# A change to a kernel

A Trainium2 kernel in raw Bass. Each change is traced through the code before it is run; then its result is given, and at the end why.

## The inputs

From the reference program:

~~~python
kernel_name = 'mk_perceiver_d1_seqx_r2_2ac3cc'
~~~

The reference program's inputs, by name, type and shape:

~~~text
x: float32 [8, 64, 512]
ctx_1024: float32 [8, 512, 512]
L0_xattn_Wq: float32 [512, 512]
L0_xattn_bq: float32 [512]
L0_xattn_Wk: float32 [512, 512]
L0_xattn_bk: float32 [512]
L0_xattn_Wv: float32 [512, 512]
L0_xattn_bv: float32 [512]
L0_xattn_Wo: float32 [512, 512]
L0_xattn_bo: float32 [512]
L0_attn_w_qkv: float32 [512, 1536]
L0_attn_proj_matrix: float32 [16, 32, 128]
L0_attn_w_out: float32 [512, 512]
L0_attn_b_out: float32 [512]
L0_ffn_gate_w: float32 [16, 512]
L0_ffn_Wg: float32 [16, 1024, 512]
L0_ffn_Wu: float32 [16, 1024, 512]
L0_ffn_Wd: float32 [16, 512, 1024]
L0_ffn_Ws_g: float32 [1024, 512]
L0_ffn_Ws_u: float32 [1024, 512]
L0_ffn_Ws_d: float32 [512, 1024]
~~~

## The kernel

This version passes the check below. Parts that the changes do not touch are left out, as marked.

~~~python
from contextlib import ExitStack
import numpy as np
import concourse.bass as bass
from concourse import mybir
F32 = mybir.dt.float32
F32R = mybir.dt.float32r
U32 = mybir.dt.uint32
ALU = mybir.AluOpType
ACT = mybir.ActivationFunctionType
AX = mybir.AxisListType
P = 128
B, L, S, D = 8, 64, 512, 512
H, HD, FEAT = 16, 32, 128
E, CAP, FF = 16, 8, 1024
TOK = B * L
NT = TOK // P
KT = D // P
NS = S // P
NF = FF // P
# ... lines 20 to 26 stand in the diff
def perceiver_block(nc, x_d, ctx_d, wq_d, bq_d, wk_d, bk_d, wv_d, bv_d, wo_d, bo_d, wqkv_d, proj_d,
                    wout_d, bout_d, gate_d, wg_d, wu_d, wd_d, wsg_d, wsu_d, wsd_d, out_d):
    main = ExitStack()
    with main:
        def sb(stack, name, shape, dt=F32):
            return stack.enter_context(nc.sbuf_tensor(name, shape, dt))
        def sem(name):
            return main.enter_context(nc.semaphore(name))
        x = sb(main, "x", [P, NT, D])
        xn_hi = sb(main, "xn_hi", [P, KT, TOK], F32R)
        ident = sb(main, "ident", [P, P])
        iota_p = sb(main, "iota_p", [P, 1])
        head_mask = sb(main, "head_mask", [P, 2])
        ones = sb(main, "ones", [P, P])
        stats = sb(main, "stats", [P, NT, 6])
        mean_var = sb(main, "mean_var", [P, NT, 2])
        var_eps = sb(main, "var_eps", [P, NT])
# ... lines 44 to 49 stand in the diff
        w_o = sb(cross, "w_o", [P, KT, D])
        bo_rows = sb(cross, "bo_rows", [P, D])
        q_T = sb(cross, "q_T", [P, KT, TOK])
        wk_hi = sb(cross, "wk_hi", [P, KT, D], F32R)
        wk_lo = sb(cross, "wk_lo", [P, KT, D], F32R)
        wv_hi = sb(cross, "wv_hi", [P, KT, D], F32R)
        wv_lo = sb(cross, "wv_lo", [P, KT, D], F32R)
# ... lines 57 to 62 left out
        first = ExitStack()
# ... lines 64 to 74 left out
        xn_lo_cross = sb(cross, "xn_lo_cross", [P, KT, TOK], F32R)
        wq_hi = sb(cross, "wq_hi", [P, KT, D], F32R)
        cross.close()
        xn_cross, wk_raw = probs[:, 0:KT], probs[:, KT:2 * KT]
        wq_raw, wv_raw = o_T, v_s
        linear = ExitStack()
        kl_halves = sb(linear, "kl_halves", [P, KT, 2, TOK], F32R)
        k_feat0 = sb(linear, "k_feat0", [P, NT, HPT * FEAT])
        first = ExitStack()
        xn_lo = sb(first, "xn_lo", [P, KT, TOK], F32R)
        first.close()
# ... lines 86 to 96 stand in the diff
        xn_lin = sb(first, "xn_lin", [P, NT, D])
# ... lines 98 to 110 stand in the diff
        q_feat = sb(linear, "q_feat", [P, H, TOK])
        first = ExitStack()
        wqkv_lo = sb(first, "wqkv_lo", [P, KT, 3 * D], F32R)
        first.close()
        kv = sb(linear, "kv", [P, NT, H, 2 * KVW])
        linear.close()
        early.close()
        proj_parts = (proj_hi, proj_lo)
# ... lines 119 to 125 left out
        first = ExitStack()
        eo_slot = sb(first, "eo_slot", [P, B, D])
        first.close()
        first = ExitStack()
# ... lines 130 to 136 left out
        first = ExitStack()
# ... lines 138 to 158 left out
        first = ExitStack()
# ... lines 160 to 169 left out
        first = ExitStack()
# ... lines 171 to 177 left out
        w_g0 = sb(moe, "w_g0", [P, KT, FF])
# ... lines 179 to 192 left out
        ps = main.enter_context(nc.psum_tensor("ps", [P, 8, BANK], F32))
        def bank(n):
            return ps[:, n, :]
        x_in, wq_in, wv_in, bias_in = (sem(f"{n}_in") for n in ("x", "wq", "wv", "bias"))
        wk_in = [sem(f"wk_in{dt}") for dt in range(KT)]
        ctx0_in = [sem(f"ctx0_in{dt}") for dt in range(KT)]
        ctx_in, wqkv_in, wo_in, wout_in, rows_in = (sem(f"{n}_in") for n in ("ctx", "wqkv", "wo", "wout", "rows"))
        proj_in, gate_in = sem("proj_in"), sem("gate_in")
        wg_in, wu_in, wd_in = ([sem(f"{n}_in{i}") for i in range(2)] for n in ("wg", "wu", "wd"))
        ws_hi_done, ws_split, hid_hi_done, hid_split = sem("ws_hi_done"), sem("ws_split"), sem("hid_hi_done"), sem("hid_split")
        gate_hi_done, gate_split = sem("gate_hi_done"), sem("gate_split")
        wsg_in, wsu_in, wsd_in = sem("wsg_in"), sem("wsu_in"), sem("wsd_in")
        consts = sem("consts")
# ... lines 206 to 217 left out
        xbias_done, res_ps, x_done = sem("xbias_done"), sem("res_ps"), sem("x_done")
        qkv_hi_done, qkv_lo_dve, qkv_lo_pool = sem("qkv_hi_done"), sem("qkv_lo_dve"), sem("qkv_lo_pool")
        xn_hi_done, xn_split = sem("xn_hi_done"), sem("xn_split")
        qkv_ps, high_done, qkv_act, qkv_dve = sem("qkv_ps"), sem("high_done"), sem("qkv_act"), sem("qkv_dve")
        proj_hi_done, proj_split = sem("proj_hi_done"), sem("proj_split")
        vbd_zero = sem("vbd_zero")
# ... lines 224 to 230 stand in the diff
            sem("scoreT_ps"), sem("spread_done"), sem("pick_ps"), sem("pick_done"))
        slot_ps, slot_done = sem("slot_ps"), sem("slot_done")
        give_ps, give_done, last_T_done = sem("give_ps"), sem("give_done"), sem("last_T_done")
# ... lines 234 to 239 left out
        y_ps, y_done, out_sent = sem("y_ps"), sem("y_done"), sem("out_sent")
        PROJ, TRANS, AV = (0, 1), ((2, 3), (5, 6)), 4
        SCORE = (5, 6, 7, 2, 5, 6, 7, 3)
# ... lines 243 to 262 stand in the diff
            ITEMS.append(("e", e))
            if e % 2 and REST:
                ITEMS.append(REST.pop(0))
        AT = {item: n for n, item in enumerate(ITEMS)}
        LAST = len(ITEMS) - 1
        Y_BANK = [n for n in range(8) if n not in (2 * (LAST % 2), 2 * (LAST % 2) + 1, 4 + LAST % 2, 6 + LAST % 2)]
        def eo_rows(e):
            halves = slice(0, SLOTS), slice(SLOTS, P)
# ... lines 271 to 285 left out
        def qkv_bank(n):
            return n % 4 if n < 8 else n - 4
# ... lines 288 to 291 left out
        def _(sp):
            for dt in range(KT):
                sp.dma_start(wk_raw[:, dt], wk_d[:, dt]).then_inc(wk_in[dt], 16)
                sp.dma_start(ctx_raw[:, dt], ctx_d[0, :, dt]).then_inc(ctx0_in[dt], 16)
            for tile, src in ((bias_k, bk_d), (bias_q, bq_d), (bias_v, bv_d)):
                sp.dma_start(tile[:], src).then_inc(bias_in, 16)
            sp.dma_start(wv_raw[:], wv_d).then_inc(wv_in, 16)
            sp.dma_start(x[:], x_d.rearrange("(t p) d -> p t d", p=P)).then_inc(x_in, 16)
            sp.dma_start(wq_raw[:], wq_d).then_inc(wq_in, 16)
            sp.dma_start(bo_rows[:], bo_d.partition_broadcast(P)).then_inc(rows_in, 16)
            with sp.Fori(1, B) as b:
                sp.wait_ge(ctx_split, b + KT - 1)
                sp.dma_start(ctx_raw[:], ctx_d[b]).then_inc(ctx_in, 16)
            sp.dma_start(w_o[:], wo_d).then_inc(wo_in, 16)
            sp.dma_start(w_qkv[:], wqkv_d).then_inc(wqkv_in, 16)
            sp.wait_ge(x_done, NT)
            sp.dma_start(bout_rows[:], bout_d.partition_broadcast(P)).then_inc(rows_in, 16)
            for q in range(4):
                sp.dma_start(proj_twice[HD * q:HD * (q + 1)], proj_d[q % 2]).then_inc(proj_in, 16)
            sp.dma_start(w_out[:], wout_d).then_inc(wout_in, 16)
            sp.wait_ge(xbias_done, 2 * NT)
            sp.dma_start(gate[:], gate_d).then_inc(gate_in, 16)
            sp.wait_ge(qkv_lo_dve, KT)
            sp.wait_ge(qkv_lo_pool, 2 * KT)
            sp.dma_start(ws_g[:], wsg_d).then_inc(wsg_in, 16)
            sp.wait_ge(kv_ps, NT * KT)
# ... lines 318 to 326 stand in the diff
                if e >= 2:
                    n = AT["e", e - 2]
                    sp.wait_ge(used, downs_upto(n) if kind == "d" else n + 1)
                sp.dma_start(tiles[e % 2][:], src[e]).then_inc(arrived[e % 2], 16)
            expert_load("g", 1)
            expert_load("u", 1)
            for e in range(2, E, 2):
                for kind, ahead in (("g", 0), ("u", 0), ("g", 1)):
                    expert_load(kind, e + ahead)
                if e == 2:
                    sp.wait_ge(give_ps, 2)
                    sp.wait_ge(last_T_done, NT)
# ... lines 339 to 341 left out
            sp.wait_ge(g_ps, AT["s", NF - 1] + 1)
            for e in range(E - 1):
                sp.wait_ge(eo_done, e + 1)
                for b in range(0 if e >= LATE else B - 1, B):
                    send_row(sp, e, b)
            for t in range(NT):
                sp.wait_ge(y_done, t + 1)
                sp.dma_start(out_d[P * t:P * (t + 1), :], x[:, t, :]).then_inc(out_sent, 16)
            sp.wait_ge(out_sent, 16 * NT)
        @block.gpsimd
        def _(pool):
# ... lines 353 to 364 stand in the diff
                pool.wait_ge(xn_done, NT * (i + 1))
                for t in range(NT):
                    pool.tensor_tensor(x[:, t, :], x[:, t, :], row_bias[:], ALU.add).then_inc(xbias_done, 1)
# ... lines 368 to 370 left out
            pool.memset(v_bd[:], 0.0).then_inc(vbd_zero, 1)
            pool.wait_ge(vbd_zero, 1)
            for par in range(2):
                rows = slice(L * par, L * (par + 1))
                pool.memset(v_bd[rows, :, :, par, HD:HD + 1], 1.0).then_inc(vbd_zero, 1)
            pool.wait_ge(vbd_zero, 3)
            for part in range(4, 12):
                tiles, cols = qkv_cols(part)
                pool.wait_ge(qkv_hi_done, part + 1)
                pool.tensor_tensor(wqkv_lo[:, tiles, cols], w_qkv[:, tiles, cols],
                                   wqkv_hi[:, tiles, cols].bitcast(F32), ALU.subtract).then_inc(qkv_lo_pool, 1)
# ... lines 382 to 384 left out
            pool.memset(eo[:], 0.0).then_inc(consts, 1)
        @block.scalar
        def _(act):
# ... lines 388 to 391 left out
            def xn_high_tile(t):
                toks = slice(P * t, P * (t + 1))
                act.wait_ge(xnT_ps, 2 * KT + t + 1)
                act.copy(xn_hi[:, :, toks], bank(t).rearrange("p (k c) -> p k c", k=KT)).then_inc(xn_hi_done, 1)
            def xn_high(k):
                for dt in range(KT):
                    act.wait_ge(xnT_ps, KT * k + dt + 1)
                    act.copy(xn_hi[:, dt, :], bank(LN_BANK[k] + dt)).then_inc(xn_hi_done, 1)
            def ctx_high(b, par):
                act.wait_ge(ctx_in, b * 16)
                act.copy(ctx_hi[:, par], ctx_raw[:]).then_inc(ctx_hi_done, 1)
            def first_high():
                for dt in range(KT):
                    act.wait_ge(wk_in[dt], 16)
                    act.copy(wk_hi[:, dt], wk_raw[:, dt]).then_inc(w_hi, 1)
                    act.wait_ge(ctx0_in[dt], 16)
                    act.copy(ctx_hi[:, 0, dt], ctx_raw[:, dt]).then_inc(ctx_hi_done, 1)
            def v_out(b, st):
                act.wait_ge(v_ps, b * NS + st + 1)
                act.copy(v_s[:, st, :], bank(PROJ[st % 2])).then_inc(v_done, 1)
            def k_out(b, ht, first=False):
                act.wait_ge(k_ps, b * KT + ht + 1)
                act.activation(k_T[:, ht, :], bank(FIRST_K + ht if first else PROJ[ht % 2]), ACT.Identity,
                               bias=bias_k[:, ht:ht + 1], scale=1.0).then_inc(k_done, 1)
            def q_out(ht):
                act.wait_ge(q_ps, ht + 1)
                act.activation(q_T[:, ht, :], bank(Q_BANK[ht]), ACT.Identity,
                               bias=bias_q_scaled[:, ht:ht + 1], scale=HD ** -0.5).then_inc(q_done, 1)
# ... lines 420 to 440 left out
            for dt in range(KT):
                act.copy(wq_hi[:, dt], wq_raw[:, dt]).then_inc(w_hi, 1)
# ... lines 443 to 458 left out
            def step(b, par, more=True):
# ... lines 460 to 473 left out
            def qkv_high(parts):
                for part in parts:
                    tiles, cols = qkv_cols(part)
                    act.copy(wqkv_hi[:, tiles, cols], w_qkv[:, tiles, cols]).then_inc(qkv_hi_done, 1)
            def heads_high(n, halves, ht):
                act.wait_ge(qkv_ps, n + 1)
                for pr in range(2):
                    rows = slice(64 * pr, 64 * (pr + 1))
                    act.copy(halves[rows, ht, pr, :], ps[rows, qkv_bank(n), :]).then_inc(high_done, 1)
            ln_std(1)
            act.wait_ge(x_done, NT)
# ... lines 485 to 492 left out
            for i in range(2):
                act.activation(proj_hi[:, :, i, :], proj_twice[:], ACT.Identity,
                               scale=head_mask[:, i:i + 1]).then_inc(proj_hi_done, 1)
            for n in range(4, 8):
                act.wait_ge(qkv_ps, n + 1)
# ... lines 498 to 510 stand in the diff
                        act.wait_ge(kv_ps, w + 1)
                        act.copy(kv[:, r, HPT * i:HPT * (i + 1), :],
# ... lines 513 to 522 stand in the diff
                    act.wait_ge(u_ps, AT["s", i - 1] + 1)
                act.copy(ws_g_hi[:], ws_g[:, i]).then_inc(ws_hi_done, 1)
                act.copy(ws_u_hi[:], ws_u[:, i]).then_inc(ws_hi_done, 1)
            def shared_high_d(i):
                if i:
                    act.wait_ge(down_ps, downs_upto(AT["s", i - 1]))
                act.copy(ws_d_hi[:], ws_d[:, i, :]).then_inc(ws_hi_done, 1)
            act.wait_ge(gate_in, 16)
# ... lines 531 to 539 stand in the diff
            xn_high_tile(1)
            ln_std(2, (3,))
            xn_high_tile(2)
# ... lines 543 to 548 stand in the diff
            def send(n):
                ready, free = min(experts_upto(n - 1), LATE), min(shared_before(n + 1), B - 1)
                was_ready, was_free = experts_upto(n - 2), shared_before(n)
# ... lines 552 to 556 left out
            def item_out(n):
                if is_expert(n):
                    act.wait_ge(hidT_ps, experts_upto(n))
                    act.copy(hid_T[:, n % 2].rearrange("p j c -> p (j c)"), bank(4 + n % 2)).then_inc(hidT_done, 1)
                else:
                    act.wait_ge(hid_done, n + 1)
                    act.copy(hid_hi[:, n % 2, :], hid[:, n % 2, :]).then_inc(hid_hi_done, 1)
                if 1 < n < LAST:
                    send(n)
                if n == LAST:
                    act.wait_ge(down_ps, downs_upto(n))
                    act.copy(hid[0:64, n % 2, :], ps[0:64, 6 + n % 2, :]).then_inc(last_done[0], 1)
                elif is_expert(n):
# ... lines 570 to 572 left out
                    act.copy(eo_of(e)[mine, :], ps[other, 6 + n % 2, :]).then_inc(half_done, 1)
            item_gelu(0)
            for g in range(2 * KT):
                half = slice(32 * (g % 2), 32 * (g % 2 + 1))
# ... lines 577 to 594 left out
        def _(dve):
            links = [0]
            def link(ins):
                links[0] += 1
                ins.then_inc(chain, 1)
                dve.wait_ge(chain, links[0])
            def ln_stats(t):
                link(dve.bn_stats(stats[:, t, :], x[:, t, :]))
                link(dve.bn_aggr(mean_var[:, t, :], stats[:, t, :]))
                dve.tensor_scalar(var_eps[:, t:t + 1], mean_var[:, t, 1:2], EPS, None, ALU.add).then_inc(stats_done, 1)
            def ln_rows(k, t, xn):
                r, v, w = rstd[:, t:t + 1], var_eps[:, t:t + 1], newton[:, t:t + 1]
                dve.wait_ge(std_done, NT * k + t + 1)
                link(dve.reciprocal(r, std[:, t:t + 1]))
                link(dve.scalar_tensor_tensor(out=w, in0=r, scalar=r, in1=v, op0=ALU.mult, op1=ALU.mult))
                link(dve.tensor_scalar(w, w, -0.5, 1.5, ALU.mult, ALU.add))
                link(dve.tensor_tensor(r, r, w, ALU.mult))
                dve.tensor_scalar(xn[:, t, :], x[:, t, :], mean_var[:, t, 0:1], r,
                                  ALU.subtract, ALU.mult).then_inc(xn_done, 1)
            def residual_ln(k, xn):
# ... lines 615 to 621 stand in the diff
            def xn_low_tile(t):
                toks = slice(P * t, P * (t + 1))
                dve.wait_ge(xn_hi_done, 2 * KT + t + 1)
# ... lines 625 to 644 left out
            def q_out(ht):
                dve.wait_ge(q_ps, ht + 1)
                dve.tensor_scalar(q_T[:, ht, :], bank(Q_BANK[ht]), bias_q[:, ht:ht + 1], HD ** -0.5,
                                  ALU.add, ALU.mult).then_inc(q_done, 1)
            def probs_T_out(b, tiles=range(KT)):
                for ht in tiles:
                    dve.wait_ge(pT_ps, b * PAIRS + 2 * ht + 2)
                    dve.tensor_copy(probs_T[:, ht % 2, 1].rearrange("p s c -> p (s c)"), bank(TRANS[ht % 2][1])).then_inc(pT_done[1], 1)
            def o_out(b):
                dve.wait_ge(o_ps, b * KT + KT)
                dve.tensor_tensor(o_T[:, :, bass.ds(b * L, L)],
                                  bank(AV)[:, 0:KT * L].rearrange("p (t l) -> p t l", l=L),
                                  bias_v[:].unsqueeze(2).to_broadcast([P, KT, L]), ALU.add).then_inc(o_done, 1)
            def normalise(b, p):
                dve.wait_ge(exp_done, b * PAIRS + p + 1)
                dve.reciprocal(row_inv[:, p:p + 1], row_sum[:, p:p + 1]).then_inc(inv_done, 1)
                dve.wait_ge(inv_done, b * PAIRS + p + 1)
                dve.tensor_scalar(probs[:, p, :], probs[:, p, :], row_inv[:, p:p + 1], None,
                                  ALU.mult).then_inc(prob_done, 1)
# ... lines 664 to 704 left out
            def step(b, par, more=True):
# ... lines 706 to 717 left out
            def qkv_low(part):
                tiles, cols = qkv_cols(part)
                dve.wait_ge(qkv_hi_done, part + 1)
                dve.tensor_tensor(wqkv_lo[:, tiles, cols], w_qkv[:, tiles, cols],
                                  wqkv_hi[:, tiles, cols].bitcast(F32), ALU.subtract).then_inc(qkv_lo_dve, 1)
            highs = [0]
            def heads_low(n, halves, ht):
                for pr in range(2):
                    rows, to = slice(64 * pr, 64 * (pr + 1)), slice(64 * (1 - pr), 64 * (2 - pr))
                    highs[0] += 1
                    dve.wait_ge(high_done, highs[0])
                    ins = dve.tensor_tensor(halves[to, ht, pr, :], ps[rows, qkv_bank(n), :],
                                            halves[rows, ht, pr, :].bitcast(F32), ALU.subtract)
                ins.then_inc(qkv_dve, 1)
# ... lines 732 to 742 left out
            for n in range(4, 8):
                dve.wait_ge(qkv_ps, n + 1)
                dve.wait_ge(vbd_zero, 3)
                dve.tensor_copy(v_bd[L:P, n - 4, :, 1, 0:HD],
                                ps[L:P, n % 4, :].rearrange("p (h c) -> p h c", c=HD)).then_inc(qkv_dve, 1)
            u = w = a = 0
            for kind, i, r in LIN_ORDER:
                if kind in "kq":
# ... lines 751 to 757 stand in the diff
                                                 in1=relus[:, u % 3, :], op0=ALU.min,
# ... lines 759 to 796 stand in the diff
                    dve.tensor_tensor(lo[:, i], raw[:, i], hi[:].bitcast(F32), ALU.subtract).then_inc(ws_split, 1)
            def shared_low_d(i):
                dve.wait_ge(ws_hi_done, 3 * i + 3)
                dve.tensor_tensor(ws_d_lo[:, i, :], ws_d[:, i, :], ws_d_hi[:].bitcast(F32), ALU.subtract).then_inc(ws_split, 1)
# ... lines 801 to 807 stand in the diff
            def over_experts(v):
                return v[:].unsqueeze(2).to_broadcast([P, NT, E])
            def item_hidden(n):
                dve.wait_ge(gelu_done, n + 1)
                dve.wait_ge(u_ps, n + 1)
                dve.tensor_tensor(hid[:, n % 2, :], hid[:, n % 2, :], bank(2 * (n % 2) + 1),
                                  ALU.mult).then_inc(hid_done, 1)
# ... lines 815 to 818 left out
            def item_sum(n):
                kind, i = ITEMS[n][:2]
                if kind == "s":
                    if shared_before(n):
                        dve.wait_ge(sx_done, NT * shared_before(n))
                    for t in range(NT):
                        dve.wait_ge(down_ps, downs_upto(n) - NT + t + 1)
                        dve.tensor_tensor(x[:, t, :], bank(shared_down_bank(n, t)), x[:, t, :], ALU.add).then_inc(sx_done, 1)
                elif n == LAST:
                    dve.wait_ge(down_ps, downs_upto(n))
                    dve.tensor_copy(hid[64:P, n % 2, :], ps[64:P, 6 + n % 2, :]).then_inc(last_done[1], 1)
                else:
                    dve.wait_ge(half_done, i + 1)
                    mine, _ = eo_rows(i)
                    dve.tensor_tensor(eo_of(i)[mine, :], ps[mine, 6 + n % 2, :], eo_of(i)[mine, :], ALU.add).then_inc(eo_done, 1)
            dve.wait_ge(logit_ps, 1)
            got = ps[:, 6, 0:NT * LGW].rearrange("p (t c) -> p t c", t=NT)[:, :, 0:E]
            link(dve.tensor_reduce(lmax[:], got, AX.X, ALU.max))
            dve.tensor_tensor(logit[:], got, over_experts(lmax), ALU.subtract).then_inc(lsub_done, 1)
# ... lines 838 to 840 left out
            dve.tensor_tensor(logit[:], logit[:], over_experts(linv), ALU.mult).then_inc(score_done, 1)
# ... lines 842 to 853 left out
            def spread(src, dst):
                flat = src[:].rearrange("e b c -> e (b c)").unsqueeze(1).to_broadcast([E, E, SLOTS])
                dve.tensor_tensor(dst[0:E], flat, own, ALU.mult).then_inc(spread_done, 1)
            spread(top_f, spread_i)
            pick2 = pick[:].rearrange("p e s -> p (e s)")
            for i in range(2):
                dve.wait_ge(pick_ps, i + 1)
# ... lines 861 to 866 stand in the diff
            item_sum(0)
            item_hidden(2)
            dve.wait_ge(pick_done, 2)
            for i in range(2):
                dve.wait_ge(pick_ps, i + 3)
                half_e = slice(E // 2 * i, E // 2 * (i + 1))
                dve.tensor_tensor(pick_w[:, :, half_e, :].rearrange("p b e c -> p e b c"),
# ... lines 874 to 880 stand in the diff
                dve.tensor_copy(give_last_T[:, t, :, slots].rearrange("p h (b c) -> p h b c", c=CAP), src).then_inc(last_T_done, 1)
            shared_low_gu(1)
            for i in range(2):
                dve.wait_ge(give_ps, i + 1)
                for par in range(2):
                    src = bank(4 + 2 * i).rearrange("p (b u l) -> p b u l", u=2, l=L).rearrange(
                        "p (t v) u l -> p t v u l", v=2)[:, :, par, par, :]
                    dst = give[:, 4 * i:4 * (i + 1), :].rearrange("p (t v) l -> p t v l", v=2)[:, :, par, :]
                    dve.tensor_copy(dst, src).then_inc(give_done, 1)
# ... lines 890 to 908 left out
            for t in range(NT):
                dve.wait_ge(y_ps, t + 1)
                dve.tensor_tensor(x[:, t, :], bank(Y_BANK[t]), x[:, t, :], ALU.add).then_inc(y_done, 1)
        @block.tensor
        def _(pe):
# ... lines 914 to 927 left out
            def first_keys():
                for dt in range(KT):
                    pe.wait_ge(w_split, dt + 1)
                    pe.wait_ge(ctx_split, dt + 1)
                    for ht in range(KT):
                        cols = slice(P * ht, P * (ht + 1))
# ... lines 934 to 938 left out
            def project_k(b, par, tiles=range(KT)):
                pe.wait_ge(ctx_split, b + KT)
                for ht in tiles:
# ... lines 942 to 945 left out
                    cols = slice(P * ht, P * (ht + 1))
                    product3(bank(PROJ[ht % 2]),
                             (lambda dt: wk_hi[:, dt, cols], lambda dt: wk_lo[:, dt, cols]),
                             (lambda dt: ctx_hi[:, par, dt, :], lambda dt: ctx_lo[:, par, dt, :])).then_inc(k_ps, 1)
            def project_v(b, par, st, first=False):
# ... lines 951 to 956 left out
                cols = slice(P * st, P * (st + 1))
# ... lines 958 to 960 left out
            def score_group(b, g):
                for t in range(2):
                    ht = 2 * g + t
                    for j in range(HPT):
                        rows, side = slice(HD * j, HD * (j + 1)), (j + t) % 2
# ... lines 966 to 968 left out
            def values_and_scores(b, par):
                for g in range(2):
                    pe.wait_ge(k_done, b * KT + 2 * g + 2)
                    if g == 0:
                        pe.wait_ge(exp_done, b * PAIRS)
                    else:
                        pe.wait_ge(exp_done, b * PAIRS + GROUP - 1)
# ... lines 976 to 978 left out
            def probs_transpose(b, ht):
                if ht == 0:
                    pe.wait_ge(exp_done, b * PAIRS + PAIRS)
                for pr in range(2):
                    pe.wait_ge(prob_done, b * PAIRS + 2 * ht + pr + 1)
                    if ht >= 2:
                        pe.wait_ge(pT_done[pr], b * KT + ht - 1)
# ... lines 986 to 989 left out
            def attend(b, ht):
                for pr in range(2):
                    pe.wait_ge(pT_done[pr], b * KT + ht + 1)
                for st in range(NS):
                    for j in range(HPT):
                        pr, side = j // 2, (j + ht) % 2
                        cols = slice(P * ht + HD * j, P * ht + HD * (j + 1))
                        ins = pe.matmul(ps[HD * j:HD * (j + 1), AV, L * ht:L * (ht + 1)], v_s[:, st, cols],
                                        probs_T[:, ht % 2, pr, st, L * side:L * (side + 1)],
                                        start=(st == 0), stop=(st == NS - 1), skip_group_check=True)
                ins.then_inc(o_ps, 1)
            def attention(b):
                pe.wait_ge(v_done, b * NS + NS)
                attend(b, 0)
                attend(b, 1)
                probs_transpose(b, 2)
# ... lines 1006 to 1012 stand in the diff
            pe.wait_ge(k_done, 2)
            ln_transpose(0, xn_cross)
            project_v(0, 0, NS - 1, first=True)
            def project_q(ht):
                cols = slice(P * ht, P * (ht + 1))
# ... lines 1018 to 1037 left out
            def step(b, par):
# ... lines 1039 to 1041 left out
                project_k(b, par, (KT - 1,))
                attention(b - 1)
                values_and_scores(b, par)
            for b in range(1, B):
                step(b, b % 2)
            probs_transpose(B - 1, 0)
            probs_transpose(B - 1, 1)
# ... lines 1049 to 1056 stand in the diff
                        behind(0)
            pe.wait_ge(o_done, B)
            pe.wait_ge(wo_in, 16)
            residual(0, o_T, w_o)
            ln_transpose(1, xn_lin)
            def qkv_out(n):
                if "act" in QKV_BY[n]:
                    pe.wait_ge(qkv_act, qkv_count(n, "act"))
                if "dve" in QKV_BY[n]:
                    pe.wait_ge(qkv_dve, qkv_count(n, "dve"))
            def qkv_project(n):
# ... lines 1068 to 1075 left out
                for dt in range(KT):
                    if n == 0:
                        pe.wait_ge(xn_split, KT + dt + 1)
                    for i, (wi, xi) in enumerate(((0, 0), (0, 1), (1, 0))):
                        if 4 <= n < 8:
                            a = xn_part[xi][:, dt, P * (n - 4):P * (n - 3)]
                            c = w_part[wi][:, dt, 2 * D:3 * D]
                        else:
                            a, c = w_part[wi][:, dt, qkv_cols(n)[1]], xn_part[xi][:, dt, :]
                        ins = pe.matmul(bank(qkv_bank(n)), a, c, start=(dt == 0 and i == 0), stop=(dt == KT - 1 and i == 2))
# ... lines 1086 to 1117 stand in the diff
                        qkv_out(7 + w)
                    for hh in range(HPT):
                        ins = pe.matmul(ps[:, 3 + w % 2, 2 * KVW * hh:2 * KVW * (hh + 1)],
                                        k_feat[i % 2][:, r, FEAT * hh:FEAT * (hh + 1)],
                                        v_bd[:, r, HPT * i + hh].rearrange("p u c -> p (u c)"), start=True, stop=True)
                    ins.then_inc(kv_ps, 1)
                    w += 1
# ... lines 1125 to 1148 stand in the diff
                for dt in range(KT):
                    ins = pe.transpose(ps[:, t, P * dt:P * (dt + 1)], xn_moe[:, t, P * dt:P * (dt + 1)], ident[:])
                ins.then_inc(xnT_ps, 1)
            residual(1, att_T, w_out, moe_transpose)
            for t in range(1, NT):
                moe_transpose(t)
            def item_up(n, weights, shared_parts, off, in_, done, steps=range(KT)):
                dst = 2 * (n % 2) + off
# ... lines 1157 to 1166 left out
                else:
                    i = ITEMS[n][1]
                    hi, lo = shared_parts
                    pe.wait_ge(ws_split, 3 * i + off + 1)
# ... lines 1171 to 1189 left out
            def item_down(n):
# ... lines 1191 to 1200 left out
                else:
# ... lines 1202 to 1206 left out
                    for t in range(NT):
                        rows = slice(P * t, P * (t + 1))
# ... lines 1209 to 1280 left out
            for b in range(B):
                rows = slice(L * (b % 2), L * (b % 2 + 1))
                pe.matmul(ps[rows, Y_BANK[b // 2], :], give[0:sent, b, :], eo_slot[0:sent, b, :], start=True, stop=False,
                          skip_group_check=True)
# ... lines 1285 to 1288 left out
            for t in range(NT):
                pe.matmul(bank(Y_BANK[t]), give_last[:, t, :], hid[:, LAST % 2, :], start=False, stop=True,
                          skip_group_check=True).then_inc(y_ps, 1)
# ... lines 1292 to 1330 left out
~~~

## The check

Each version is built for the chip and then run in the instruction-level simulator with its race detector on. The run must end, and the outputs must be finite and agree with the reference within bounds. A version can fail by a data race, a semaphore race, a deadlock, NaN or inf, wrong values, a read of memory that it has not written, or a refusal by the build. The simulator fills memory that was never written with NaN and refuses most reads of bytes that still belong to an earlier tile.

## Change 1, to the kernel above

~~~diff
--- before.py
+++ after.py
@@ -20,7 +20,7 @@
 HPT = P // HD
 PAIRS = H // 2
 SLOTS = B * CAP
-KVW = 48
+KVW = 34
 LGW = 32
 EPS = 1e-5
 BANK = 512
@@ -44,6 +44,7 @@
         std = sb(main, "std", [P, NT])
         rstd = sb(main, "rstd", [P, NT])
         newton = sb(main, "newton", [P, NT])
+        den_eps = sb(main, "den_eps", [P, 1])
         early = ExitStack()
         w_qkv = sb(early, "w_qkv", [P, KT, 3 * D])
         cross = ExitStack()
@@ -86,11 +87,11 @@
         k_feat1 = sb(linear, "k_feat1", [P, NT, HPT * FEAT])
         k_feat = (k_feat0, k_feat1)
         v_bd = sb(linear, "v_bd", [P, NT, H, 2, KVW])
-        rows = ExitStack()
-        att = sb(rows, "att", [P, NT, D])
-        att_T = sb(rows, "att_T", [P, KT, TOK])
-        rows.close()
-        ql_halves = sb(linear, "ql_halves", [P, KT, 2, TOK], F32R)
+        proj_twice = sb(linear, "proj_twice", [P, PAIRS, FEAT])
+        den = sb(linear, "den", [P, 2, TOK // 2])
+        sb(linear, "gap_linear", [P, 256])
+        q_l = sb(linear, "q_l", [P, KT, TOK])
+        att_T = sb(linear, "att_T", [P, KT, TOK])
         bout_rows = sb(linear, "bout_rows", [P, D])
         proj_hi = sb(linear, "proj_hi", [P, PAIRS, 2, FEAT], F32R)
         first = ExitStack()
@@ -98,13 +99,8 @@
         first.close()
         proj_lo = sb(linear, "proj_lo", [P, PAIRS, 2, FEAT], F32R)
         w_out = sb(linear, "w_out", [P, KT, D])
-        first = ExitStack()
-        proj_twice = sb(first, "proj_twice", [P, PAIRS, FEAT])
-        first.close()
         relus = sb(linear, "relus", [P, 3, BANK])
         exps = sb(linear, "exps", [P, 3, BANK])
-        den = sb(linear, "den", [P, 8, 8])
-        den_inv = sb(linear, "den_inv", [P, 8, 8])
         first = ExitStack()
         wqkv_hi = sb(first, "wqkv_hi", [P, KT, 3 * D], F32R)
         first.close()
@@ -224,7 +220,7 @@
         feat_ps, fexp_done, frelu_done, feat_done = (
             sem("feat_ps"), sem("fexp_done"), sem("frelu_done"), sem("feat_done"))
         kv_ps, kv_done, att_ps, att_done = sem("kv_ps"), [sem("kv_done_act"), sem("kv_done_dve")], sem("att_ps"), sem("att_done")
-        attT_ps, attT_act, attT_dve = sem("attT_ps"), sem("attT_act"), sem("attT_dve")
+        den_done = sem("den_done")
         logit_ps, lsub_done, lexp_done, score_done = (
             sem("logit_ps"), sem("lsub_done"), sem("lexp_done"), sem("score_done"))
         scoreT_ps, spread_done, pick_ps, pick_done = (
@@ -243,20 +239,23 @@
         GROUP = PAIRS // 2
         FIRST_K = 4
         Q_BANK = (3, 4, 0, 1)
-        LN_BANK, RES_BANK = (2, 4, 0), (0, 4)
-        ATT_BANK = (0, 1, 2, 7)
-        LIN_ORDER = [("p", 8, 0), ("k", 0, 0), ("k", 0, 1), ("p", 9, 0), ("k", 0, 2), ("k", 0, 3), ("p", 10, 0), ("p", 11, 0)]
-        for ahead, behind in ((("k", 1), ("kv", 0)), (("k", 2), ("kv", 1)), (("k", 3), ("kv", 2)),
-                              (("q", 0), ("kv", 3))):
-            for r in range(4):
-                LIN_ORDER += [(*ahead, r), (*behind, r)]
-        LIN_ORDER += [("q", 1, r) for r in range(4)]
+        LN_BANK, RES_BANK = (2, 4, 0), ((0, 1, 2, 3), (5, 6, 7, 4))
+        def four(kind, i):
+            return [(kind, i, r) for r in range(NT)]
+        def woven(ahead, behind):
+            return [step for pair in zip(ahead, behind) for step in pair]
+        LIN_ORDER = [("p", 8, 0)] + four("k", 0) + [("p", 9, 0)] + four("k", 1) + [("p", 10, 0), ("p", 11, 0)]
+        LIN_ORDER += four("kv", 0)[:2] + four("q", 0) + four("kv", 0)[2:]
+        LIN_ORDER += woven(four("k", 2), four("kv", 1)) + four("q", 1)
+        LIN_ORDER += woven(four("k", 3), four("kv", 2)) + four("q", 2) + four("kv", 3) + four("q", 3)
+        LIN_ORDER += [("att", i, half) for i in range(KT) for half in range(2)]
+        UNIT = {step: u for u, step in enumerate(step for step in LIN_ORDER if step[0] in "kq")}
+        FEAT_BANK = [u % 3 if u < 8 else (2, 0, 1, 5, 6, 7)[(u - 8) % 6] for u in range(len(UNIT))]
+        def unit_of_bank_before(u):
+            return max((v for v in range(u) if FEAT_BANK[v] == FEAT_BANK[u]), default=None)
         def act_relus(u):
-            return u % 2 == 0 or u >= NT * KT
-        for t in range(NT):
-            LIN_ORDER += [("q", 2 + t // 2, 2 * t % 4), ("q", 2 + t // 2, 2 * t % 4 + 1), ("att", 0, t)]
-        LIN_ORDER += [("att", 1, t) for t in range(NT)]
-        QKV_BY = [("dve",)] * 4 + [("act", "dve")] * 4 + [("dve",)] * 4
+            return u % 2 == 0
+        QKV_BY = [("dve",)] * 4 + [("act", "dve")] * 4 + [("act",)] * 4
         SHARED = [("s", i) for i in range(NF)]
         ITEMS, REST = SHARED[:1], SHARED[1:]
         for e in range(E):
@@ -318,9 +317,9 @@
             sp.dma_start(ws_u[:], wsu_d).then_inc(wsu_in, 16)
             sp.dma_start(w_u0[:], wu_d[0]).then_inc(wu_in[0], 16)
             sp.dma_start(w_d0[:], wd_d[0]).then_inc(wd_in[0], 16)
+            sp.wait_ge(att_done, 2 * KT)
+            sp.dma_start(w_g0[:], wg_d[0]).then_inc(wg_in[0], 16)
             sp.dma_start(ws_d[:], wsd_d).then_inc(wsd_in, 16)
-            sp.wait_ge(att_done, 2 * NT)
-            sp.dma_start(w_g0[:], wg_d[0]).then_inc(wg_in[0], 16)
             def expert_load(kind, e):
                 tiles, src, arrived, used = {"g": (w_g, wg_d, wg_in, g_ps), "u": (w_u, wu_d, wu_in, u_ps),
                                              "d": (w_d, wd_d, wd_in, down_ps)}[kind]
@@ -353,12 +352,13 @@
             pool.memset(ident[:], 0.0).then_inc(consts, 1)
             pool.memset(ones[:], 1.0).then_inc(consts, 1)
             pool.memset(head_mask[:], 0.0).then_inc(consts, 1)
+            pool.memset(den_eps[:], 1e-8).then_inc(consts, 1)
             pool.iota(iota_p[:], [[0, 1]], base=0, channel_multiplier=1,
                       allow_small_or_imprecise_dtypes=True).then_inc(consts, 1)
-            pool.wait_ge(consts, 4)
+            pool.wait_ge(consts, 5)
             for hh in range(HPT):
                 pool.memset(head_mask[HD * hh:HD * (hh + 1), hh % 2:hh % 2 + 1], 1.0).then_inc(consts, 1)
-            pool.wait_ge(consts, 4 + HPT)
+            pool.wait_ge(consts, 5 + HPT)
             pool.affine_select(out=ident[:], in_=ident[:], compare_op=ALU.not_equal, fill=1.0, base=0,
                                pattern=[[-1, P]], channel_multiplier=1).then_inc(consts, 1)
             def add_row_bias(i, row_bias):
@@ -498,13 +498,16 @@
                 act.wait_ge(vbd_zero, 3)
                 act.copy(v_bd[0:L, n - 4, :, 0, 0:HD],
                          ps[0:L, n % 4, :].rearrange("p (h c) -> p h c", c=HD)).then_inc(qkv_act, 1)
-            u = w = 0
+            act.wait_ge(consts, HPT + 6)
+            u = w = a = 0
             for kind, i, r in LIN_ORDER:
                 if kind in "kq":
                     act.wait_ge(feat_ps, u + 1)
-                    act.activation(exps[:, u % 3, :], bank(u % 3), ACT.Exp).then_inc(fexp_done, 1)
+                    if u >= 3:
+                        act.wait_ge(feat_done, u - 2)
+                    act.activation(exps[:, u % 3, :], bank(FEAT_BANK[u]), ACT.Exp).then_inc(fexp_done, 1)
                     if act_relus(u):
-                        act.activation(relus[:, u % 3, :], bank(u % 3), ACT.Relu).then_inc(frelu_done, 1)
+                        act.activation(relus[:, u % 3, :], bank(FEAT_BANK[u]), ACT.Relu).then_inc(frelu_done, 1)
                     u += 1
                 elif kind == "kv":
                     if w % 2 == 0:
@@ -513,10 +516,13 @@
                                  ps[:, 3, 0:HPT * 2 * KVW].rearrange("p (h c) -> p h c", h=HPT)).then_inc(kv_done[0], 1)
                     w += 1
                 elif kind == "p":
-                    heads_high(i, ql_halves, i - 8)
-            for dt in (0, 2):
-                act.wait_ge(attT_ps, dt + 1)
-                act.copy(att_T[:, dt, :], bank(ATT_BANK[dt])).then_inc(attT_act, 1)
+                    act.wait_ge(qkv_ps, i + 1)
+                    act.copy(q_l[:, i - 8, :], bank(qkv_bank(i))).then_inc(qkv_act, 1)
+                else:
+                    act.wait_ge(att_ps, a + 1)
+                    act.activation(den[:, a % 2, :], ps[:, 3 + a % 2, TOK // 2:TOK], ACT.Identity, bias=den_eps[:, 0:1],
+                                   scale=1.0).then_inc(den_done, 1)
+                    a += 1
             def shared_high_gu(i):
                 if i:
                     act.wait_ge(g_ps, AT["s", i - 1] + 1)
@@ -531,9 +537,7 @@
             act.copy(gate_hi[:], gate[:]).then_inc(gate_hi_done, 1)
             act.wait_ge(wsg_in, 16)
             act.wait_ge(wsu_in, 16)
-            act.wait_ge(wsd_in, 16)
             shared_high_gu(0)
-            shared_high_d(0)
             ln_std(2, (0, 1))
             xn_high_tile(0)
             ln_std(2, (2,))
@@ -543,6 +547,8 @@
             xn_high_tile(3)
             act.wait_ge(lsub_done, 1)
             act.activation(logit[:], logit[:], ACT.Exp).then_inc(lexp_done, 1)
+            act.wait_ge(wsd_in, 16)
+            shared_high_d(0)
             def item_gelu(n):
                 act.wait_ge(g_ps, n + 1)
                 act.activation(hid[:, n % 2, :], bank(2 * (n % 2)), ACT.Gelu).then_inc(gelu_done, 1)
@@ -615,7 +621,7 @@
                 for t in range(NT):
                     dve.wait_ge(xbias_done, NT * (k - 1) + t + 1)
                     dve.wait_ge(res_ps, NT * (k - 1) + t + 1)
-                    dve.tensor_tensor(x[:, t, :], bank(RES_BANK[k - 1] + t), x[:, t, :], ALU.add).then_inc(x_done, 1)
+                    dve.tensor_tensor(x[:, t, :], bank(RES_BANK[k - 1][t]), x[:, t, :], ALU.add).then_inc(x_done, 1)
                     dve.wait_ge(x_done, NT * (k - 1) + t + 1)
                     ln_stats(t)
                     ln_rows(k, t, xn)
@@ -751,7 +757,7 @@
                     dve.wait_ge(fexp_done, u + 1)
                     dst = k_feat[i % 2][:, r, :] if kind == "k" else q_feat[:, 4 * i + r, :]
                     if kind == "k" and i >= 2:
-                        dve.wait_ge(kv_ps, NT * (i - 1))
+                        dve.wait_ge(kv_ps, NT * (i - 2) + r + 1)
                     if act_relus(u):
                         dve.wait_ge(frelu_done, sum(act_relus(v) for v in range(u + 1)))
                         dve.scalar_tensor_tensor(out=dst, in0=exps[:, u % 3, :], scalar=1.0,
@@ -759,38 +765,22 @@
                                                  op1=ALU.add).then_inc(feat_done, 1)
                     else:
                         link(dve.tensor_scalar(exps[:, u % 3, :], exps[:, u % 3, :], 1.0, None, ALU.min))
-                        dve.scalar_tensor_tensor(out=dst, in0=bank(u % 3), scalar=0.0, in1=exps[:, u % 3, :],
+                        dve.scalar_tensor_tensor(out=dst, in0=bank(FEAT_BANK[u]), scalar=0.0, in1=exps[:, u % 3, :],
                                                  op0=ALU.max, op1=ALU.add).then_inc(feat_done, 1)
                     u += 1
-                elif kind == "p":
-                    heads_low(i, ql_halves, i - 8)
                 elif kind == "kv":
                     if w % 2:
                         dve.wait_ge(kv_ps, w + 1)
                         dve.tensor_copy(kv[:, r, HPT * i:HPT * (i + 1), :],
                                         ps[:, 4, 0:HPT * 2 * KVW].rearrange("p (h c) -> p h c", h=HPT)).then_inc(kv_done[1], 1)
                     w += 1
-                else:
-                    dve.wait_ge(att_ps, a + 1)
-                    first = 3 + 2 * (a % 2)
-                    got = [ps[L * par:L * (par + 1), first:first + 2, 0:HPT * 2 * KVW].rearrange(
-                        "p k (h u c) -> p k h u c", h=HPT, u=2)[:, :, :, par, :] for par in range(2)]
-                    for par in range(2):
-                        ins = dve.tensor_scalar(den[L * par:L * (par + 1), a, :].rearrange("p (k h) -> p k h", k=2),
-                                                got[par][:, :, :, HD], 1e-8, None, ALU.add)
-                    link(ins)
-                    link(dve.reciprocal(den_inv[:, a, :], den[:, a, :]))
-                    for par in range(2):
-                        rows = slice(L * par, L * (par + 1))
-                        ins = dve.tensor_tensor(att[rows, r, 256 * i:256 * (i + 1)].rearrange("p (k h c) -> p k h c", k=2, h=HPT),
-                                                got[par][:, :, :, 0:HD],
-                                                den_inv[rows, a, :].rearrange("p (k h) -> p k h", k=2).unsqueeze(3).to_broadcast(
-                                                    [L, 2, HPT, HD]), ALU.mult)
-                    ins.then_inc(att_done, 1)
+                elif kind == "att":
+                    rows = slice(TOK // 2 * r, TOK // 2 * (r + 1))
+                    dve.wait_ge(den_done, a + 1)
+                    link(dve.reciprocal(den[:, a % 2, :], den[:, a % 2, :]))
+                    dve.tensor_tensor(att_T[:, i, rows], ps[:, 3 + a % 2, 0:TOK // 2], den[:, a % 2, :],
+                                      ALU.mult).then_inc(att_done, 1)
                     a += 1
-            for dt in (1, 3):
-                dve.wait_ge(attT_ps, dt + 1)
-                dve.tensor_copy(att_T[:, dt, :], bank(ATT_BANK[dt])).then_inc(attT_dve, 1)
             def shared_low_gu(i):
                 for j, (lo, raw, hi) in enumerate(((ws_g_lo, ws_g, ws_g_hi), (ws_u_lo, ws_u, ws_u_hi))):
                     dve.wait_ge(ws_hi_done, 3 * i + j + 1)
@@ -801,7 +791,6 @@
             dve.wait_ge(gate_hi_done, 1)
             dve.tensor_tensor(gate_lo[:], gate[:], gate_hi[:].bitcast(F32), ALU.subtract).then_inc(gate_split, 1)
             shared_low_gu(0)
-            shared_low_d(0)
             residual_ln(2, xn_moe)
             for t in range(NT):
                 xn_low_tile(t)
@@ -861,6 +850,7 @@
                 cols = slice(BANK * i, BANK * (i + 1))
                 dve.tensor_scalar(pick2[:, cols], bank(4 + i), iota_p[:, 0:1], None, ALU.is_equal).then_inc(pick_done, 1)
             spread(top_w, spread_w)
+            shared_low_d(0)
             item_hidden(0)
             hidden_low(0)
             item_hidden(1)
@@ -874,7 +864,7 @@
                                   pick[:, half_e, :].rearrange("p e (b c) -> p e b c", b=B),
                                   bank(6 - 2 * i).rearrange("p (e b c) -> p e b c", e=E // 2, b=B), ALU.mult).then_inc(pick_done, 1)
             dve.wait_ge(pick_done, 4)
-            dve.wait_ge(consts, HPT + 6)
+            dve.wait_ge(consts, HPT + 7)
             for t in range(NT):
                 slots = slice(2 * CAP * t, 2 * CAP * (t + 1))
                 src = pick_w[:, 2 * t:2 * t + 2, E - 1, :].unsqueeze(1).to_broadcast([P, 2, 2, CAP])
@@ -1006,7 +996,7 @@
                 probs_transpose(b, 3)
                 attend(b, 2)
                 attend(b, 3)
-            pe.wait_ge(consts, HPT + 5)
+            pe.wait_ge(consts, HPT + 6)
             first_keys()
             for st in range(NS - 1):
                 project_v(0, 0, st, first=True)
@@ -1049,8 +1039,10 @@
             attention(B - 1)
             def residual(k, rows_T, w, behind=None):
                 for t in range(NT):
+                    if k == 1 and t % 2 == 0:
+                        pe.wait_ge(att_done, 2 * KT - 1 + t // 2)
                     for dt in range(KT):
-                        ins = pe.matmul(bank(RES_BANK[k] + t), rows_T[:, dt, P * t:P * (t + 1)], w[:, dt, :],
+                        ins = pe.matmul(bank(RES_BANK[k][t]), rows_T[:, dt, P * t:P * (t + 1)], w[:, dt, :],
                                         start=(dt == 0), stop=(dt == KT - 1))
                     ins.then_inc(res_ps, 1)
                     if behind and t == 2:
@@ -1086,32 +1078,43 @@
                 ins.then_inc(qkv_ps, 1)
             for n in range(8):
                 qkv_project(n)
+            def feature_bank_free(u):
+                before = unit_of_bank_before(u)
+                if before is None:
+                    qkv_out(4 + FEAT_BANK[u])
+                else:
+                    pe.wait_ge(feat_done, before + 1)
             u = w = a = 0
             for kind, i, r in LIN_ORDER:
                 if kind == "p":
                     qkv_project(i)
-                elif kind in "kq":
+                elif kind == "k":
                     if u == 0:
                         pe.wait_ge(proj_split, 2)
-                    if u < 3 or (kind, r) == ("q", 0):
-                        qkv_out(4 + u if u < 3 else 8 + i)
-                    if u >= 3:
-                        pe.wait_ge(feat_done, u - 2)
-                    if kind == "k":
-                        for pr in range(2):
-                            for part in range(2):
-                                ins = pe.matmul(ps[:, u % 3, 2 * FEAT * pr:2 * FEAT * (pr + 1)],
-                                                kl_halves[:, i, pr, P * r:P * (r + 1)],
-                                                proj_parts[part][:, 2 * i + pr].rearrange("p h f -> p (h f)"),
-                                                start=(part == 0), stop=(part == 1))
-                    else:
+                    feature_bank_free(u)
+                    for pr in range(2):
                         for part in range(2):
-                            ins = pe.matmul(bank(u % 3), proj_parts[part][:, 2 * i + r // 2, r % 2, :],
-                                            ql_halves[:, i, r // 2, :], start=(part == 0), stop=(part == 1))
+                            ins = pe.matmul(ps[:, FEAT_BANK[u], 2 * FEAT * pr:2 * FEAT * (pr + 1)],
+                                            kl_halves[:, i, pr, P * r:P * (r + 1)],
+                                            proj_parts[part][:, 2 * i + pr].rearrange("p h f -> p (h f)"),
+                                            start=(part == 0), stop=(part == 1))
                     ins.then_inc(feat_ps, 1)
                     u += 1
+                elif kind == "q":
+                    if r == 0:
+                        qkv_out(8 + i)
+                        for j in range(HPT):
+                            feature_bank_free(u + j)
+                        for j in range(HPT):
+                            dims = slice(HD * j, HD * (j + 1))
+                            for side in range(2):
+                                feats = slice(64 * side, 64 * (side + 1))
+                                ins = pe.matmul(ps[feats, FEAT_BANK[u + j], :], proj_twice[dims, 2 * i + j // 2, feats],
+                                                q_l[dims, i, :], start=True, stop=True)
+                            ins.then_inc(feat_ps, 1)
+                    u += 1
                 elif kind == "kv":
-                    pe.wait_ge(feat_done, 4 * i + r + 1)
+                    pe.wait_ge(feat_done, UNIT["k", i, r] + 1)
                     if w >= 2:
                         pe.wait_ge(kv_done[w % 2], w // 2)
                     else:
@@ -1125,24 +1128,24 @@
                 else:
                     for done in kv_done:
                         pe.wait_ge(done, NT * KT // 2)
-                    pe.wait_ge(feat_done, 16 + 8 * (i + 1))
+                    pe.wait_ge(feat_done, UNIT["q", i, HPT - 1] + 1)
                     if a >= 2:
                         pe.wait_ge(att_done, a - 1)
-                    for h in range(2 * HPT):
-                        ins = pe.matmul(ps[:, 3 + 2 * (a % 2) + h // HPT, 2 * KVW * (h % HPT):2 * KVW * (h % HPT + 1)],
-                                        q_feat[:, 8 * i + h, P * r:P * (r + 1)], kv[:, r, 8 * i + h, :],
-                                        start=True, stop=True)
+                    for b in range(B // 2 * r, B // 2 * (r + 1)):
+                        t, side, col = b // 2, b % 2, L * (b % (B // 2))
+                        for off, cols in ((0, None), (TOK // 2, HD)):
+                            for j in range(HPT):
+                                h = HPT * i + j
+                                if cols is None:
+                                    weights = kv[:, t, h, KVW * side:KVW * side + HD]
+                                else:
+                                    weights = kv[:, t, h, KVW * side + HD:KVW * side + HD + 1].to_broadcast([P, HD])
+                                ins = pe.matmul(ps[HD * j:HD * (j + 1), 3 + a % 2, off + col:off + col + L], weights,
+                                                q_feat[:, h, L * b:L * (b + 1)], start=True, stop=True,
+                                                skip_group_check=True)
                     ins.then_inc(att_ps, 1)
                     a += 1
-            pe.wait_ge(feat_done, 32)
-            for t in range(NT):
-                pe.wait_ge(att_done, NT + t + 1)
-                for dt in range(KT):
-                    ins = pe.transpose(ps[:, ATT_BANK[dt], P * t:P * (t + 1)], att[:, t, P * dt:P * (dt + 1)], ident[:])
-                    if t == NT - 1:
-                        ins.then_inc(attT_ps, 1)
-            pe.wait_ge(attT_act, 2)
-            pe.wait_ge(attT_dve, 2)
+            pe.wait_ge(feat_done, len(UNIT))
             pe.wait_ge(wout_in, 16)
             def moe_transpose(t):
                 pe.wait_ge(xn_done, 2 * NT + t + 1)
~~~

### Trace

1. The hunks in order:
   - KVW goes 48→34.
   - `den_eps` is added, with consts +1.
   - The linear layout becomes `proj_twice`, `den`, `gap_linear`, `q_l`, `att_T` after `v_bd`. `att`, `ql_halves`, `den_inv` and the old `den` go.
   - `den_done` replaces the attT semaphores.
   - RES_BANK becomes lists, and LIN_ORDER is rewritten with UNIT and FEAT_BANK. `act_relus` and QKV_BY 8..11 change.
   - SP moves `ws_d` behind att_done.
   - The Pool consts counts change.
   - The ACT linear loop is edited, and `shared_high_d(0)` moves later.
   - DVE: the kv_ps wait for k units is loosened, attention divides in transposed form, and `shared_low_d(0)` moves.
   - PE: the bank waits, the q features from `proj_twice`/`q_l`, the attention matmuls and the residual waits change.

2. consts: ident, ones, head_mask, den_eps and iota make 5. Four head masks make 9, the affine select 10, the eo memset 11. PE waits HPT+6 = 10, ACT 10, DVE HPT+7 = 11. All agree in the printed lines. Any consts wait in left-out lines cannot be checked.

3. Layout in bytes from the start of linear:
   - kl_halves takes 16384, k_feat0 8192, k_feat1 8192.
   - v_bd takes 4·16·2·34·4 = 17408, proj_twice 4096, den 2048 and the gap 1024. That is 24576, the old v_bd size (4·16·2·48·4).
   - q_l 8192 plus att_T 8192 equal the old ql_halves, so bout_rows does not move. Dropping the old den pair lowers wqkv_hi and q_feat by 512 bytes, and kv shrinks. Space is no issue.

4. Does the proj_twice DMA land on live cross data? It follows `sp.wait_ge(x_done, NT)`, and x_done is incremented by DVE after res_ps, so the first residual's matmuls, which follow all attention work on PE, are done. proj_twice and den stay live past kv_ps = 16 (q3 and attention), where SP starts loading `ws_u`, `w_u0`, `w_d0`. The MoE layout is left out, so that overlap cannot be settled. ws_d and w_g0 wait for att_done 8, after the last den read.

5. Feature banks. Units are k0 0–3, k1 4–7, q0 8–11, k2 12–15, q1 16–19, k3 20–23, q2 24–27, q3 28–31. q0 gets banks 2,0,1,5; k2 gets 6,7,2,0; q1 gets 1,5,6,7; q3 gets 1,5,6,7. The four banks of each q group are distinct, so the group's four row tiles of 32 partitions do not access one bank at the same time, which the Trainium skill's PSUM page rules out. First uses: u=11 in bank 5 calls `qkv_out(9)`, and p9 is in bank 9−4 = 5. u=12 and 13 call 10 and 11 for banks 6 and 7. These match.

6. exps and relus have three slots. ACT waits `feat_done, u - 2`, so at u=3 unit 0 has been consumed, and at u=31 unit 28. DVE's unit u−3 needs nothing from ACT beyond that unit, so there is no cycle.

7. q head mapping: `proj_twice[HD*q...] = proj_d[q % 2]`, and head 4i+j uses pair 2i+j//2 at rows 32j, whose parity is j%2. That is the head wanted. proj_twice's load reaches PE through `proj_split`, judging by the hi copy that reads it. The q_l copy increments qkv_act, awaited by `qkv_out(8 + i)`.

8. Attention: `kv[:, t, h, KVW*side...]` with t=b//2, side=b%2 follows v_bd's block layout, and column HD holds the ones sum. Banks are 3 and 4. a=0 waits kv_done 8 on both engines, and a≥2 waits att_done a−1. ACT reads the upper half first, then DVE after den_done reads the lower half. den[a%2] is rewritten only after att_ps a+1, itself behind att_done a−1. Ordered.

9. Residual 1: t=0 waits att_done 7, which is a=6, (3,0): tokens 0–255 for every i. t=2 waits 8. Banks 5,6,7 are past feat_done 32; bank 4 is past att_done 8. Closed by `2 * KT - 1 + t // 2`.

10. The shared d split: ws_hi_done goes 2 (g,u) then 3 (d), and DVE makes ws_split 3 before `shared_low_gu(1)`. No printed line makes a cycle.

11. The loosened k_feat wait: k2 row r waits kv_ps r+1, the count after kv(0,r), which read that row. k3 row r waits 4+r+1, after kv(1,r). Correct for reuse of k_feat rows.

12. What about the first writer of k_feat1? `xn_lo = sb(first, "xn_lo", [P, KT, TOK], F32R)` is followed by `first.close()`, and the next allocation is `k_feat1` with [P, NT, 512]. Both are 8192 bytes directly behind k_feat0, so k_feat1 lies exactly on xn_lo, row r on xn_lo's dt=r.

13. Who still reads xn_lo then? `qkv_project` multiplies by `xn_part[xi][:, dt, :]` with xi=1, the low part, for every projection. xn_part's definition is left out, but xn_lo is the linear phase's low half. The old order put ("p",10) and ("p",11) before any ("k",1). The new order is p8, k0, p9, k1 (units 4–7), p10, p11.

14. Running it: DVE writes `k_feat[1][:, 0, :]` at unit 4. The only waits are fexp_done 5 and frelu_done; the kv_ps wait applies only for i ≥ 2. PE unit 7 uses bank 1 and waits feat_done 5, so row 0 is already overwritten before p10. PE then issues p10, whose dt=1..3 read the bytes of rows 1, 2, 3, written by units 5, 6, 7.

15. Does anything order those writes with p10? PE's last feat_done wait before p10 is 5; feat_done 6, 7, 8 are awaited only at q0, after p11. The `n == 0` wait does not apply. Eight qkv_project lines are left out, but nothing printed there or in the order supplies feat_done 8, and such a wait would still leave the low part destroyed. So DVE's write of k_feat1[:, 1..3] and PE's read of xn_lo are unordered.

16. kv and q_feat against wqkv: their first writers follow feat_ps or kv_ps increments after p11 on PE, and matmuls complete in order, so the wqkv overlays hold. This also shows that only k_feat1 is out of place.

17. Ranking: the race between k1's feature writes and p10/p11's reads of xn_lo is met in the linear phase on every schedule. Row 0 would also give wrong q values for heads 8–15, but only at the output comparison. A clash with the MoE loads remains unseen and comes later. The forecast is a data race.

Verdict before the run: it fails with a data race (chance of passing: 7 in 100).

### Result

The version read memory that it had not written, or went out of bounds.

~~~text
RuntimeError: Attempt to read data for sbuf tensor xn_lo (id: 47) accessed memory that's potentially conflicting with
  - k_feat1 (line 32, 
~~~

## Trying a fix

Steps 12 to 15 found this fault: the message's xn_lo is the tensor being read and k_feat1 the one conflicting with it; the rest is cut. The repair must order p10 and p11 before k1. Moving them leaves the layout alone.

~~~diff
--- before.py
+++ after.py
@@ -245,5 +245,5 @@
         def woven(ahead, behind):
             return [step for pair in zip(ahead, behind) for step in pair]
-        LIN_ORDER = [("p", 8, 0)] + four("k", 0) + [("p", 9, 0)] + four("k", 1) + [("p", 10, 0), ("p", 11, 0)]
+        LIN_ORDER = [("p", 8, 0)] + four("k", 0) + [("p", 9, 0), ("p", 10, 0), ("p", 11, 0)] + four("k", 1)
         LIN_ORDER += four("kv", 0)[:2] + four("q", 0) + four("kv", 0)[2:]
         LIN_ORDER += woven(four("k", 2), four("kv", 1)) + four("q", 1)
~~~

The first k_feat1 write follows feat_ps 5, which PE now raises after p11, so every xn_lo read is complete. Unit numbers, FEAT_BANK and the semaphore totals stay; p10 and p11 write banks 6 and 7, while k1 uses 0 to 2. No new wait cycle appears. The remaining risk is hidden: ws_u, w_u0 or w_d0 may be loaded after kv_ps 16 over proj_twice or den, whose MoE layout is left out. Chance of passing: 82 in 100.

The patched version passed the check.

The run confirms that p10 and p11 placed ahead of k1 let the check pass; the patched version was not run on a chip. This cures the fault: `k_feat1` is first written after p11's reads. It gives up only k1's place ahead of the last two q projections. The repair need not order p10 and p11 before k1, as was said before the patch. Another place to mend is `xn_lo`'s slot: under `att_T`, also 8192 bytes, its first overwrite would follow p11.

## Why change 1 failed

The rule that decides is the check's own: the simulator refuses most reads of bytes that another tensor has taken. `k_feat1` may be written only after the last read of `xn_lo`. Before the change, `LIN_ORDER` protected these lines by placing p10 and p11 ahead of any k1 step.

A chip would be harmed (not run): q for heads 8–15 would be built from k features in place of at least the dt=0 slice of the low half.

The trace in hindsight. Steps 12 to 15 found the place; step 17 chose the wrong kind. It says "Row 0 would also give wrong q values for heads 8–15, but only at the output comparison". That assumed a read of overwritten bytes goes unnoticed until the end, while the check also refuses reads of bytes that belong to another tile.

Step 14 already held the decision: feat_done 5 orders unit 4's write before p10's read of dt=0. An ordered overwrite is not a race. It is certain on every schedule, and p10 reads dt=0 ahead of dt=1..3, whose clash with rows 1 to 3 step 15 rightly found unordered in the printed lines. Step 17 gave that certainty ("on every schedule") to the race instead. Ranking the earlier one first gives the refused read.

The clash with the MoE loads that steps 4 and 17 left open did not show as a second fault: the patched version keeps `proj_twice` and `den` where they were and passed.

To carry over. When a change reorders phases over aliased SBUF tensors, list the last reader of each old tensor against the first writer of the new one. If a semaphore orders that write before the read, forecast a refused read of another tensor's bytes, since the simulator refuses most such reads, and not a race.
